# A change to a kernel

A Trainium2 kernel in Tile for eight cores. Each change is traced through the code before it is run; then its result is given, and at the end why.

## The inputs

From the reference program:

~~~python
kernel_name = 'mk_seq_postln_d1_jaxref_r8_450cb3'
_drawn_inputs = setup_float32
def setup_float32(seed: int=0):
    np.random.seed(seed)
    _w = jnp.asarray
    def _L0_attn_setup():
        import jax, jax.numpy as jnp
        import numpy as np
        import math
        EMBED_DIM = 128
        NUM_HEADS = 16
        HEAD_DIM = EMBED_DIM // NUM_HEADS
        key = jax.random.key(0)
        ks = jax.random.split(key, 5)
        B, S, D = (2, 256, EMBED_DIM)
        s = 1.0 / math.sqrt(D)
        x = jax.random.normal(ks[0], (B, S, D), dtype=jnp.float32)
        W_qkv = jax.random.normal(ks[1], (3 * D, D), dtype=jnp.float32) * s
        b_qkv = jax.random.normal(ks[2], (3 * D,), dtype=jnp.float32) * 0.01
        W_out = jax.random.normal(ks[3], (D, D), dtype=jnp.float32) * s
        b_out = jax.random.normal(ks[4], (D,), dtype=jnp.float32) * 0.01
        return {'x': x, 'W_qkv': W_qkv, 'b_qkv': b_qkv, 'W_out': W_out, 'b_out': b_out}
    _L0_attn_in = _L0_attn_setup()
    def _L0_ffn_setup():
        import jax, jax.numpy as jnp
        import numpy as np
        TOP_K = 8
        key = jax.random.key(0)
        ks = jax.random.split(key, 6)
        B, S, D, F, E = (2, 128, 128, 64, 64)
        x = jax.random.normal(ks[0], (B, S, D), dtype=jnp.float32)
        centroids = jax.random.normal(ks[1], (E, D), dtype=jnp.float32) * 0.05
        expert_biases = jnp.zeros((E,), dtype=jnp.float32)
        Ws_up = jax.random.normal(ks[2], (D, F), dtype=jnp.float32) / np.sqrt(D)
        Ws_down = jax.random.normal(ks[3], (F, D), dtype=jnp.float32) / np.sqrt(F)
        W_up = jax.random.normal(ks[4], (E, D, F), dtype=jnp.float32) / np.sqrt(D)
        W_down = jax.random.normal(ks[5], (E, F, D), dtype=jnp.float32) / np.sqrt(F)
        return {'x': x, 'centroids': centroids, 'expert_biases': expert_biases, 'Ws_up': Ws_up, 'Ws_down': Ws_down, 'W_up': W_up, 'W_down': W_down}
    _L0_ffn_in = _L0_ffn_setup()
    _d = {'L0_attn_x': _L0_attn_in['x'], 'L0_attn_W_qkv': _L0_attn_in['W_qkv'], 'L0_attn_b_qkv': _L0_attn_in['b_qkv'], 'L0_attn_W_out': _L0_attn_in['W_out'], 'L0_attn_b_out': _L0_attn_in['b_out'], 'L0_ffn_centroids': _L0_ffn_in['centroids'], 'L0_ffn_expert_biases': _L0_ffn_in['expert_biases'], 'L0_ffn_Ws_up': _L0_ffn_in['Ws_up'], 'L0_ffn_Ws_down': _L0_ffn_in['Ws_down'], 'L0_ffn_W_up': _L0_ffn_in['W_up'], 'L0_ffn_W_down': _L0_ffn_in['W_down']}
    _x0 = _d['L0_attn_x']
    _d['L0_attn_x'] = jax.random.normal(jax.random.fold_in(jax.random.key(0), 1), (4, 1024, 128), dtype=_x0.dtype)
    del _x0
    return _d
def setup_float32(seed=0):
    import zlib
    import numpy as np
    out = dict(_drawn_inputs(seed))
    spreads = {'L0_ffn_expert_biases': (0.0, 0.1)}
    factors = {}
    for name, (base, spread) in spreads.items():
        noise = np.random.default_rng([zlib.crc32(name.encode()), seed]).standard_normal(out[name].shape)
        drawn = base * np.exp(spread * noise) if base else spread * noise
        out[name] = jnp.asarray(drawn.astype(out[name].dtype))
    for name, factor in factors.items():
        out[name] = (out[name] * factor).astype(out[name].dtype)
    return out
def setup_inputs():
    return {k: jnp.asarray(v).astype(jnp.bfloat16) for k, v in setup_float32(0).items()}
~~~

## The kernel

This version passes the check below. Parts that the changes do not touch are left out, as marked.

~~~python
from collections import deque
from itertools import chain
import numpy as np
import ml_dtypes
import concourse.bass as bass
import concourse.tile as tile
from concourse import mybir
from concourse.masks import make_identity
BF = mybir.dt.bfloat16
F32 = mybir.dt.float32
ACTF = mybir.ActivationFunctionType
ALU = mybir.AluOpType
AX = mybir.AxisListType
ET = mybir.EngineType
S = 1024
H = 16
E = 64
NQ = 512
GROUPS = [(0, 256), (256, 128), (384, 128)]
NA = 384
MOE_ORDER = {ET.Activation}
DIST = [1e9] * H
KD = 12
KF = 25
DIAG_SHIFT = 48.0
RT8 = float(np.sqrt(8.0))
SAFE = 20.0
def input_shard_spec():
    return {"L0_attn_x": (("core_a", "core_b"), None, None)}
def _bf(a):
    return np.asarray(a, dtype=np.float32).astype(ml_dtypes.bfloat16)
def _tables():
    slopes = 2.0 ** (-0.5 * np.arange(H))
    ct = np.zeros((128, 3, 4), np.float32)
    tabs = np.zeros((128, S + NQ + 64), np.float32)
    u = np.arange(S)
    halves = (((u // 128) * 128).astype(np.float32), (u % 128).astype(np.float32))
    k = np.arange(128)
    d = np.abs(k[:, None] - k[None, :])
    mask = np.zeros((128, H, 128), np.float32)
    for h in range(H):
        t, g = divmod(h, 4)
        b = 32 * g
        v = slopes[h] * np.sqrt(8.0)
        shift = float(_bf(v * DIAG_SHIFT))
        mask[:, h, :] = np.exp(shift / np.sqrt(8.0) - slopes[h] * d)
        pieces = []
        for _ in range(3):
            p = float(_bf(v))
            pieces.append(p)
            v -= p
        ct[b + 8:b + 11, 0, t] = 1.0
        tabs[b:b + 8, S + NQ + 16 * t + h] = 1.0
        ct[b + 11, 0, t] = shift
        ct[b + 24, 0, t] = shift
        for w, sg in ((1, 1.0), (2, -1.0)):
            ct[b + 11, w, t] = -1.0
            ct[b + 24, w, t] = 1.0
        for i, p in enumerate(pieces):
            for j in range(2):
                ct[b + 18 + 2 * i + j, 0, t] = p
                tabs[b + 12 + 2 * i + j, :S] = halves[j]
                tabs[b + 18 + 2 * i + j, S:S + NQ] = -halves[j][:NQ]
                for w, sg in ((1, 1.0), (2, -1.0)):
                    ct[b + 12 + 2 * i + j, w, t] = sg * p
    pt = np.zeros((8, 128, 256), np.float32)
    for core in range(8):
        if core % 2 == 0:
            pt[core, :, :128] = np.eye(128)
        else:
            pt[core, :, 128:] = np.eye(128)[:, ::-1]
    return ct, _bf(tabs), _bf(mask), _bf(pt)
def _segments(q0, q1, hp):
    segs = []
    dist = max(DIST[hp], DIST[hp + 1])
    for kb in range(8):
        a = max(q0, int(max(-1e6, 128 * kb - dist)))
        b = min(q1, int(min(1e6, 128 * kb + 128 + dist)))
        if a >= b:
            continue
        cuts = sorted({a, b} | {x for x in (128 * kb, 128 * kb + 128) if a < x < b})
        for p, q in zip(cuts, cuts[1:]):
            kind = "m" if q <= 128 * kb else ("p" if p >= 128 * kb + 128 else "d")
            segs.append((kb, p, q, kind))
    return segs
def _units(segs, width=512):
    units, cur, used = [], [], 0
    for kb, a, b, kind in segs:
        while a < b:
            n = min(width - used, b - a)
            if n > 0:
                cur.append((kb, a, a + n, kind, used))
                used += n
                a += n
            if used == width:
                units.append((cur, used))
                cur, used = [], 0
    if cur:
        units.append((cur, used))
    return units
def kernel(tc, ins, outs):
# ... lines 102 to 112 left out
    cw_d = [nc.dram_tensor(f"cw_scratch{g}", [2, 32, n], BF) for g, (_, n) in enumerate(GROUPS[:-1])]
    with (
        tc.sbuf_pool(name="const", bufs=1) as cst,
        tc.sbuf_pool(name="work", bufs=2) as wk,
        tc.psum_pool(name="psS", bufs=3) as psS,
        tc.psum_pool(name="psO", bufs=1) as psO,
        tc.psum_pool(name="psM", bufs=1) as psM,
    ):
        def st(shape, dt, name):
            return cst.tile(shape, dt, name=name)
        xs = st([128, 8, 128], BF, "xs")
        pt = st([128, 256], BF, "pt")
        wq = st([128, 3, 128], BF, "wq")
        idb = st([128, 128], BF, "idb")
        ctab = st([128, 3, 4], F32, "ctab")
        tabs = st([128, S + NQ + 64], BF, "tabs")
        bcol = st([128, 2], BF, "bcol")
        idpad = st([128, 4, 128], BF, "idpad")
        mask = st([128, H, 128], BF, "mask")
        wo = st([128, 128], BF, "wo")
        bvc = st([128, 1], BF, "bvc")
# ... lines 134 to 160 left out
        nc.sync.dma_start(out=wd[:], in_=ins["L0_ffn_W_down"].rearrange("(i two) f d -> (two f) i d", two=2))
        wpad = st([128, 2, 4, 128], BF, "wpad")
        nc.vector.memset(wpad[:], 0.0)
        nc.vector.memset(idpad[:], 0.0)
        nc.vector.tensor_copy(
            idpad[:].rearrange("p t (g m) -> p (t g) m", m=32)[:, :, 0:8], idb[:].rearrange("p (h m) -> p h m", m=8)
        )
        vaug = st([128, 8, H, 32], BF, "vaug")
        nc.gpsimd.memset(vaug[:, 0:4], 1.0)
        nc.gpsimd.memset(vaug[:, 4:8], 1.0)
        nhalf = st([128, 4], F32, "nhalf")
        nc.gpsimd.memset(nhalf[:], -0.5)
        onev = st([16, 1], BF, "onev")
        nc.gpsimd.memset(onev[:], 1.0)
        flag = st([1, 1], mybir.dt.int32, "flag")
        sqq = st([128, 4, NQ], BF, "sqq")
        sqk = st([128, 4, S], BF, "sqk")
        warm = st([1, 8], F32, "warm")
        nc.vector.memset(warm[:], 0.0)
        idf = st([128, 128], F32, "idf")
        pf = st([128, 128], F32, "pf")
        cvec = st([128, 3, 4], F32, "cvec")
        xT = st([128, S], BF, "xT")
        qT = st([128, 2, 4, NQ], BF, "qT")
        kT = st([128, 4, S], BF, "kT")
        wvo = st([128, 2, 128], BF, "wvo")
        x1 = st([128, 4, 128], F32, "x1")
        x1T = st([128, NQ], F32, "x1T")
        x1b = st([128, NQ], BF, "x1b")
        cwT = st([64, NQ], BF, "cwT")
        res = st([128, 4, 128], BF, "res")
        sel = st([64, E, 64], BF, "sel")
        cenT = st([128, 64], F32, "cenT")
        biasb = st([128, 128], F32, "biasb")
        cwb = [st([128, 32, n], BF, f"cwb{g}") for g, (_, n) in enumerate(GROUPS[:-1])]
        at = [st([128, n // 128, H, 8], BF, f"at{g}") for g, (_, n) in enumerate(GROUPS)]
        osb = [st([128, 4, n], F32, f"osb{g}") for g, (_, n) in enumerate(GROUPS)]
        def s_tile(name):
            return psS.tile([128, 2, 512], F32, name=name, tag="S")
        sus = []
        for g, (c0, n) in enumerate(GROUPS):
            for t in range(4):
                ua = _units(_segments(c0, c0 + n, 4 * t))
                ub = _units(_segments(c0, c0 + n, 4 * t + 2))
                m = max(len(ua), len(ub))
                for i in range(m):
                    sus.append((g, t, [u[i] if i < len(u) else None for u in (ua, ub)], i == 0, i == m - 1))
        first = {}
        lastu = {}
        for i, (g, t, us, _, _) in enumerate(sus):
            for hh in range(2):
                if us[hh] is not None:
                    lastu[(g, t, hh)] = i
        def scores(i):
            g, t, us, _, _ = sus[i]
            tiles = []
            work = [[], []]
            for hh in range(2):
                if us[hh] is None:
                    tiles.append(None)
                    continue
                sp = s_tile("sp")
                tiles.append(sp)
                for kb, a, b, kind, off in us[hh][0]:
                    for e in range(2):
                        work[hh].append((sp[:, e, off:off + b - a], 32 * (2 * hh + e), kb, a, b, kind))
            for j in range(0, max(len(w) for w in work), 2):
                for hh in range(2):
                    for o, r0, kb, a, b, kind in work[hh][j:j + 2]:
                        kk = KD if kind == "d" else KF
                        nc.tensor.matmul(
                            o, lhsT=kT[r0:r0 + kk, t, kb * 128:(kb + 1) * 128],
                            rhs=qT[r0:r0 + kk, 1 if kind == "m" else 0, t, a:b],
                            start=True, stop=True,
                        )
            return tiles
        def exps(i, tiles):
            g, t, us, _, _ = sus[i]
            ps = []
            for hh in range(2):
                if us[hh] is None:
                    ps.append(None)
                    continue
                unit, used = us[hh]
                p = wk.tile([128, 2, 512], BF, name="p", tag="p", bufs=8)
                nc.scalar.activation(p[:, :, 0:used], tiles[hh][:, :, 0:used], ACTF.Exp, scale=float(1.0 / RT8))
                ps.append(p)
            return ps
        def masks(i, ps):
            g, t, us, _, _ = sus[i]
            for hh in range(2):
                if us[hh] is None:
                    continue
                hp = 4 * t + 2 * hh
                p = ps[hh]
                for kb, a, b, kind, off in us[hh][0]:
                    if kind == "d":
                        m0 = a - 128 * kb
                        nc.vector.tensor_mul(
                            p[:, :, off:off + b - a], p[:, :, off:off + b - a], mask[:, hp:hp + 2, m0:m0 + b - a]
                        )
        def exact_attention():
            dist = wk.tile([128, 128], F32, name="dist", tag="dist", bufs=1)
            nc.sync.dma_start(out=dist[:], in_=dist_d[:, :])
            for t in range(4):
                lm = wk.tile([128, 4, 128], F32, name="lm", tag="lm", bufs=1)
                for gi in range(4):
                    slope = 2.0 ** (-0.5 * (4 * t + gi))
                    shift = float(_bf(slope * np.sqrt(8.0) * DIAG_SHIFT)) / RT8
                    nc.vector.tensor_scalar(lm[:, gi, :], dist[:], -slope, shift, op0=ALU.mult, op1=ALU.add)
                for jj in range(4):
                    o = psO.tile([128, 4, 32], F32, name="xo", tag="O")
                    for gi in range(4):
                        r0 = 32 * gi
                        sp = s_tile("xs")
                        for kb in range(8):
                            kk = KD if kb == jj else KF
                            nc.tensor.matmul(
                                sp[:, kb // 4, (kb % 4) * 128:(kb % 4 + 1) * 128],
                                lhsT=qT[r0:r0 + kk, 1 if kb > jj else 0, t, jj * 128:(jj + 1) * 128],
                                rhs=kT[r0:r0 + kk, t, kb * 128:(kb + 1) * 128], start=True, stop=True,
                            )
                        sb = wk.tile([128, 8, 128], F32, name="xsb", tag="xsb", bufs=1)
                        nc.vector.tensor_scalar(
                            sb[:].rearrange("p k n -> p (k n)"), sp[:].rearrange("p a n -> p (a n)"), 1.0 / RT8, None, op0=ALU.mult
                        )
                        nc.vector.tensor_add(sb[:, jj, :], sb[:, jj, :], lm[:, gi, :])
                        mx = wk.tile([128, 1], F32, name="xmx", tag="xmx")
                        nc.vector.tensor_reduce(mx[:], sb[:].rearrange("p k n -> p (k n)"), axis=AX.X, op=ALU.max, negate=True)
                        p = wk.tile([128, 2, 512], BF, name="p", tag="p", bufs=8)
                        pk = p[:].rearrange("p a (k n) -> p (a k) n", n=128)
                        nc.scalar.activation(pk, sb[:], ACTF.Exp, bias=mx[:])
                        tp = psS.tile([128, 8, 128], BF, name="xtp", tag="S")
                        for kb in range(8):
                            nc.tensor.transpose(tp[:, kb, :], pk[:, kb, :], idb[:])
                        p2 = wk.tile([128, 2, 512], BF, name="p", tag="p", bufs=8)
                        p2k = p2[:].rearrange("p a (k n) -> p (a k) n", n=128)
                        nc.vector.tensor_copy(p2k, tp[:])
                        for kb in range(8):
                            nc.tensor.matmul(
                                o[:, gi, :], lhsT=p2k[:, kb, :], rhs=vaug[:, kb, 4 * t + gi, :], start=kb == 0, stop=kb == 7
                            )
                    oc = wk.tile([128, 128], F32, name="xoc", tag="xoc", bufs=1)
                    nc.vector.tensor_copy(oc[:], o[:].rearrange("p h m -> p (h m)"))
                    ot = psM.tile([128, 128], F32, name="xot", tag="M")
                    nc.tensor.transpose(ot[:], oc[:], idf[:])
                    for g, (c0, n) in enumerate(GROUPS):
                        if c0 <= jj * 128 < c0 + n:
                            nc.vector.tensor_copy(osb[g][:, t, jj * 128 - c0:jj * 128 - c0 + 128], ot[:])
            norm_t(0, 0, 2)
            for g in range(len(GROUPS) - 1):
                for _ in fill_post(g):
                    pass
        oacc = {}
        def pvs(i, ps):
            g, t, us, fst, lst = sus[i]
            c0, n = GROUPS[g]
            if fst:
                oacc[0] = psO.tile([128, n], F32, name="o", tag="O")
            o = oacc[0]
            work = [[], []]
            for hh in range(2):
                if us[hh] is None:
                    continue
                merged = []
                for kb, a, b, kind, off in us[hh][0]:
                    if merged and merged[-1][0] == kb and merged[-1][2] == a:
                        merged[-1][2] = b
                    else:
                        merged.append([kb, a, b, off])
                for mi, (kb, a, b, off) in enumerate(merged):
                    last = lastu[(g, t, hh)] == i and mi == len(merged) - 1
                    for e in range(2):
                        work[hh].append((kb, a, b, off, 2 * hh + e, e, last))
            for j in range(0, max(len(w) for w in work), 2):
                for hh in range(2):
                    for kb, a, b, off, gi, e, last in work[hh][j:j + 2]:
                        key = (g, t, gi)
                        nc.tensor.matmul(
                            o[32 * gi:32 * gi + 32, a - c0:b - c0],
                            lhsT=vaug[:, kb, 4 * t + gi, :], rhs=ps[hh][:, e, off:off + b - a],
                            start=key not in first, stop=last, skip_group_check=True,
                            tile_position=(0, 32 * gi),
                        )
                        first[key] = True
            if lst:
                nc.vector.tensor_copy(osb[g][:, t, :], o[:])
        with tc.manual_schedule(engines={ET.PE, ET.Activation, ET.DVE}):
            nc.scalar.activation(warm[:], warm[:], ACTF.Exp)
            wT = psM.tile([128, 3, 128], BF, name="wT", tag="M")
# ... lines 351 to 359 left out
            for half in range(2):
                xp = s_tile("xp")[:, 0, :]
                xps.append(xp)
                for j in range(4):
                    b = half * 4 + j
                    o = xp[:, j * 128:(j + 1) * 128]
                    nc.tensor.matmul(o, lhsT=xs[:, b, :], rhs=pt[:, 0:128], start=True, stop=False)
                    nc.tensor.matmul(o, lhsT=xs[:, 7 - b, :], rhs=pt[:, 128:256], start=False, stop=True)
                if half == 0:
                    nc.vector.tensor_copy(xT[:, 0:256], xps[0][:, 0:256])
                    nc.vector.tensor_copy(xT[:, 256:512], xps[0][:, 256:512])
                    bp = psO.tile([128, 4, 2], F32, name="bp", tag="O")
                    for t in range(4):
                        nc.tensor.matmul(bp[:, t, :], lhsT=idpad[:, t, :], rhs=bcol[:], start=True, stop=True)
                    for w, a in ((0, 1), (1, 0), (2, 0)):
                        nc.vector.tensor_add(cvec[:, w, :], ctab[:, w, :], bp[:, :, a])
                    k0 = s_tile("k0")
                    for c in (0, 256):
                        nc.tensor.matmul(k0[:, 0, c:c + 256], lhsT=wpad[:, 1, 0, :], rhs=xT[:, c:c + 256], start=True, stop=True)
                        nc.tensor.matmul(k0[:, 1, c:c + 256], lhsT=wpad[:, 0, 0, :], rhs=xT[:, c:c + 256], start=True, stop=True)
            nc.scalar.copy(xT[:, 512:1024], xps[1])
            def evac_k(t, ps, c0, a, b):
                nc.vector.scalar_tensor_tensor(
                    kT[:, t, c0 + a:c0 + b], ps[:, a:b], cvec[:, 0, t:t + 1], tabs[:, c0 + a:c0 + b], op0=ALU.add, op1=ALU.add
                )
            def proj_k(t, c0, ps):
                nc.tensor.matmul(ps, lhsT=wpad[:, 1, t, :], rhs=xT[:, c0:c0 + 512], start=True, stop=True)
                evac_k(t, ps, c0, 0, 512)
            def evac_q(t, ps, w, a, b):
                nc.vector.scalar_tensor_tensor(
                    qT[:, w, t, a:b], ps[:, a:b], cvec[:, 1 + w, t:t + 1], tabs[:, S + a:S + b],
                    op0=ALU.add, op1=ALU.add if w == 0 else ALU.subtract,
                )
            def proj_v(half, ps):
                for j in range(4):
                    kb = half * 4 + j
                    nc.tensor.matmul(
                        ps[:, j * 128:(j + 1) * 128], lhsT=xT[:, kb * 128:(kb + 1) * 128], rhs=wvo[:, 0, :], start=True, stop=True
                    )
                nc.vector.tensor_copy(
                    vaug[:, half * 4:half * 4 + 4, :, 0:8], ps.rearrange("p (b h m) -> p b h m", b=4, m=8)
                )
            q0 = k0[:, 1, :]
            evac_k(0, k0[:, 0, :], 0, 0, 256)
            for w in range(2):
                evac_q(0, q0, w, 0, 256)
            tiles = scores(0)
            evac_k(0, k0[:, 0, :], 0, 256, 512)
            m1 = psM.tile([128, 512], F32, name="m1", tag="M")
            proj_v(0, m1[:])
            for w in range(2):
                evac_q(0, q0, w, 256, 512)
            def fill_setup():
                ps = psM.tile([128, 512], F32, name="f", tag="M")
                proj_k(0, 512, ps[:])
                nc.vector.tensor_copy(idf[:], idb[:])
                yield
                ps = psM.tile([128, 512], F32, name="f", tag="M")
                proj_v(1, ps[:])
                yield
                for t in range(1, 4):
                    ps = psM.tile([128, 512], F32, name="f", tag="M")
                    proj_k(t, 0, ps[:])
                    yield
                    ps = psM.tile([128, 512], F32, name="f", tag="M")
                    nc.tensor.matmul(ps[:], lhsT=wpad[:, 0, t, :], rhs=xT[:, 0:512], start=True, stop=True)
                    for w in range(2):
                        evac_q(t, ps[:], w, 0, 512)
                    yield
                    ps = psM.tile([128, 512], F32, name="f", tag="M")
                    proj_k(t, 512, ps[:])
                    yield
                for t in range(4):
                    nc.gpsimd.tensor_mul(sqq[:, t, :], qT[:, 0, t, :], qT[:, 0, t, :])
                    nc.gpsimd.tensor_mul(sqk[:, t, :], kT[:, t, :], kT[:, t, :])
                nc.vector.tensor_add(pf[:], pt[:, 0:128], pt[:, 128:256])
                nc.gpsimd.tensor_copy(sel[:], idb[0:64, 0:64].unsqueeze(2).broadcast_to([64, E, 64]))
                ps = psM.tile([128, 128], BF, name="f", tag="M")
                nc.tensor.transpose(ps[:], wo[:], idb[:])
                nc.vector.tensor_copy(wvo[:, 1, :], ps[:])
                bvr = wk.tile([128, 128], BF, name="bvr", tag="bvr")
                nc.vector.tensor_copy(bvr[:], bvc[:].broadcast_to([128, 128]))
                yield
                ps = psM.tile([128, 128], F32, name="f", tag="M")
                nc.tensor.matmul(ps[:], lhsT=bvr[:], rhs=wvo[:, 1, :], start=True, stop=True)
                nc.vector.tensor_add(biasb[:], ps[:], boutb[:])
                yield
                ps = psM.tile([128, 64], BF, name="f", tag="M")
                nc.tensor.transpose(ps[:], cen[:], idb[0:64, 0:64])
                nc.vector.tensor_copy(cenT[:], ps[:])
                yield
                norm_t(0, 0, 2)
                yield
                yield from guard()
            def guard():
                onesb = tabs[:, S + NQ:].rearrange("p (t h) -> p t h", t=4)
                top = wk.tile([16, 4], F32, name="gtop", tag="gtop")
                for i, sq in enumerate((sqq, sqk[:, :, 0:512], sqk[:, :, 512:1024])):
                    ps = psM.tile([16, 512], F32, name="f", tag="M")
                    for t in range(4):
                        nc.tensor.matmul(ps[:], lhsT=onesb[:, t, :], rhs=sq[:, t, :], start=t == 0, stop=t == 3)
                    nc.vector.tensor_reduce(top[:, i:i + 1], ps[:], axis=AX.X, op=ALU.max)
                    yield
                nc.vector.tensor_max(top[:, 1:2], top[:, 1:2], top[:, 2:3])
                nc.vector.tensor_mul(top[:, 3:4], top[:, 0:1], top[:, 1:2])
                ok = wk.tile([16, 1], BF, name="ok", tag="ok")
                nc.vector.tensor_scalar(ok[:], top[:, 3:4], 8.0 * SAFE * SAFE, None, op0=ALU.is_le)
                ps = psM.tile([1, 1], F32, name="f", tag="M")
                nc.tensor.matmul(ps[:], lhsT=ok[:], rhs=onev[:], start=True, stop=True)
                nc.vector.tensor_copy(flag[:], ps[:])
                yield
            def norm_t(g, ta, tb):
                nt = GROUPS[g][1] // 128
                m = tb - ta
                ot = psM.tile([128, nt, m, 128], F32, name="ot", tag="M")
                for t in range(ta, tb):
                    for j in range(nt):
                        nc.tensor.transpose(ot[:, j, t - ta, :], osb[g][:, t, j * 128:(j + 1) * 128], idf[:])
                ov = ot[:].rearrange("p j t (g m) -> p j (t g) m", m=32)
                rden = wk.tile([128, nt, 4 * m, 1], F32, name="rden", tag="rden")
                nc.vector.reciprocal(rden[:], ov[:, :, :, 8:9])
                nc.vector.tensor_mul(
                    at[g][:, :, 4 * ta:4 * tb, :], ov[:, :, :, 0:8], rden[:].broadcast_to([128, nt, 4 * m, 8])
                )
            def fill_post(g):
                c0, n = GROUPS[g]
                nt = n // 128
                j0 = c0 // 128
                norm_t(g, 0 if nt == 1 else 2, 4)
                yield 1
                aT = psM.tile([128, nt, 128], BF, name="aT", tag="M")
                for j in range(nt):
                    nc.tensor.transpose(aT[:, j, :], at[g][:, j].rearrange("p h m -> p (h m)"), idb[:])
                attT = wk.tile([128, nt, 128], BF, name="attT", tag="attT")
                nc.vector.tensor_copy(attT[:], aT[:])
                yield
                z = psM.tile([128, nt, 128], F32, name="z", tag="M")
                for j in range(nt):
                    jj = j0 + j
                    nc.tensor.matmul(z[:, j, :], lhsT=pt[:, 0:128], rhs=xs[:, jj, :], start=True, stop=False)
                    nc.tensor.matmul(z[:, j, :], lhsT=pt[:, 128:256], rhs=xs[:, 7 - jj, :], start=False, stop=False)
                    nc.tensor.matmul(z[:, j, :], lhsT=attT[:, j, :], rhs=wvo[:, 1, :], start=False, stop=True)
                zsb = wk.tile([128, nt, 128], F32, name="zsb", tag="zsb")
                nc.vector.tensor_add(zsb[:], z[:], biasb[:].unsqueeze(1).broadcast_to([128, nt, 128]))
                stats = wk.tile([128, nt, 6], F32, name="stats", tag="stats")
                mv = wk.tile([128, nt, 2], F32, name="mv", tag="mv")
# ... lines 506 to 514 left out
                xt = psM.tile([128, nt, 128], F32, name="xt", tag="M")
# ... lines 516 to 520 left out
                af = psM.tile([128, nt, E], F32, name="af", tag="M")
# ... lines 522 to 525 left out
                bi = wk.tile([128, nt, E], F32, name="bi", tag="bi")
                nc.vector.tensor_add(bi[:], af[:], ebias[:].unsqueeze(1).broadcast_to([128, nt, E]))
                top = wk.tile([128, nt, 8], F32, name="top", tag="top")
                rep = wk.tile([128, nt, E], F32, name="rep", tag="rep")
# ... lines 530 to 534 left out
                msk = wk.tile([128, nt, E], F32, name="msk", tag="msk")
                nc.vector.tensor_tensor(msk[:], rep[:], bi[:], op=ALU.not_equal)
                yield
                sg = wk.tile([128, nt, E], F32, name="sg", tag="sg")
                nc.scalar.activation(sg[:], af[:], ACTF.Tanh, scale=0.5)
                w2 = wk.tile([128, nt, E], F32, name="w2", tag="w2")
                nc.vector.tensor_scalar(sg[:], sg[:], 0.5, 0.5, op0=ALU.mult, op1=ALU.add)
                nc.vector.tensor_mul(w2[:], sg[:], msk[:])
                sm = wk.tile([128, nt, 1], F32, name="sm", tag="sm")
                nc.vector.tensor_reduce(sm[:], w2[:], axis=AX.X, op=ALU.add)
                nc.vector.tensor_scalar(sm[:], sm[:], 1e-8, None, op0=ALU.add)
                nc.vector.reciprocal(sm[:], sm[:])
                cw = wk.tile([128, nt, E], BF, name="cw", tag="cw")
                nc.vector.tensor_mul(cw[:], w2[:], sm[:].broadcast_to([128, nt, E]))
                yield 2
                cT = psM.tile([64, nt, 128], BF, name="cT", tag="M")
                for j in range(nt):
                    nc.tensor.transpose(cT[:, j, :], cw[:, j, :], idb[:])
                nc.vector.tensor_copy(cwT[:, c0:c0 + n], cT[:].rearrange("p j q -> p (j q)"))
                if g < len(GROUPS) - 1:
                    nc.sync.dma_start(out=cw_d[g][:, :, :].rearrange("two i n -> i two n"), in_=cwT[:, c0:c0 + n])
                    for e2 in range(2):
                        nc.sync.dma_start(
                            out=cwb[g][64 * e2:64 * e2 + 64].rearrange("p i n -> p (i n)"),
                            in_=cw_d[g][e2].rearrange("i n -> (i n)").unsqueeze(0).partition_broadcast(64),
                        )
                yield
            def rstd_of(mv, nt):
                vpe = wk.tile([128, nt], F32, name="vpe", tag="vpe")
                nc.vector.tensor_scalar(vpe[:], mv[:, :, 1], 1e-5, None, op0=ALU.add)
                rstd = wk.tile([128, nt], F32, name="rstd", tag="rstd")
                nc.gpsimd.tensor_tensor(rstd[:], vpe[:], nhalf[:, 0:nt], op=ALU.pow)
                return rstd
            fill = fill_setup()
            pend = deque()
            def retire():
                i, ps = pend.popleft()
                pvs(i, ps)
                if i + 1 == len(sus) or sus[i + 1][0] != sus[i][0]:
                    return fill_post(sus[i][0])
                return iter(())
            more = None
            for i in range(len(sus)):
                ps = exps(i, tiles)
                if len(pend) == 2:
                    fill = chain(fill, retire())
                more = next(fill, None) if more != 2 else 1
                if i + 1 < len(sus):
                    tiles = scores(i + 1)
                if more == 1:
                    more = next(fill, None)
                masks(i, ps)
                pend.append((i, ps))
            last = [retire() for _ in range(len(pend))][-1]
            for _ in fill:
                pass
            fill = last
        safe = nc.values_load(flag[:], min_val=0, max_val=16)
        with tc.If(safe < 16):
            exact_attention()
        with tc.manual_schedule(engines=MOE_ORDER):
            def norm_out(dn, j0, nt):
                stats = wk.tile([128, nt, 6], F32, name="stats2", tag="stats2")
                mv = wk.tile([128, nt, 2], F32, name="mv2", tag="mv2")
                for j in range(nt):
                    nc.vector.bn_stats(stats[:, j, :], dn[:, j, :])
                    nc.vector.bn_aggr(mv[:, j, :], stats[:, j, :])
                rstd = rstd_of(mv, nt)
                yield
                for j in range(nt):
                    nc.vector.tensor_scalar(
                        res[:, j0 + j, :], dn[:, j, :], mv[:, j, 0:1], rstd[:, j:j + 1], op0=ALU.subtract, op1=ALU.mult
                    )
            lastg = len(GROUPS) - 1
            mu = [(0, u) for u in range(8)] + [(1, 0), (1, 1)] + [(2, u) for u in range(4)] + [(1, 2), (1, 3)]
            dn_a = psO.tile([128, NA], F32, name="dna", tag="O")
            dn_b = {}
            def shared(g0, c0, n):
                sh = s_tile("sh")[0:64, 0, 0:n]
                nc.tensor.matmul(sh, lhsT=wsu[:], rhs=x1b[:, c0:c0 + n], start=True, stop=True)
                shs = wk.tile([64, n], BF, name=f"shs{g0}", tag=f"shs{g0}", bufs=1)
                nc.scalar.activation(shs[:], sh, ACTF.Silu)
                return shs
            def up(k):
# ... lines 619 to 628 left out
                hs = wk.tile([128, npu, n], BF, name="hs", tag="hs", bufs=5)
                nc.scalar.activation(hs[:], uv, ACTF.Silu)
                return hs
            def gate(k, hs):
# ... lines 633 to 635 left out
                gs = wk.tile([128, npu, n], BF, name="gs", tag="gs", bufs=4)
# ... lines 637 to 664 left out
            def fill_out(g):
                c0, n = GROUPS[g]
                ds = wk.tile([128, n], F32, name="dsa", tag="dsa", bufs=2)
                nc.vector.tensor_add(ds[:], dn_a[:, c0:c0 + n], x1T[:, c0:c0 + n])
                yield
                dt = s_tile("dta")[:, 0, 0:n].rearrange("p (j d) -> p j d", d=128)
                for j in range(n // 128):
                    nc.tensor.transpose(dt[:, j, :], ds[:, j * 128:(j + 1) * 128], idf[:])
                yield from norm_out(dt, c0 // 128, n // 128)
                send(g)
                yield
            def open_b(shs):
                dn = psM.tile([128, 1, 128], F32, name="dnb", tag="M")
                nc.tensor.matmul(dn[:, 0, :], lhsT=pf[:], rhs=x1[:, NA // 128, :], start=True, stop=False, skip_group_check=True)
                nc.tensor.matmul(dn[:, 0, :], lhsT=shs[:], rhs=wsd[:], start=False, stop=False, skip_group_check=True)
                dn_b[0] = dn
            def moe(fill):
                hold = 0
                def step():
                    nonlocal hold
                    if hold:
                        hold = 0
                    else:
                        with tc.high_priority():
                            hold = next(fill, None) == 2
# ... lines 690 to 697 left out
                def fill_out_b():
                    yield from norm_out(dn_b[0], NA // 128, 1)
                    send(lastg)
                    yield
                def finish():
                    nonlocal outs_
                    k, gs = prev.popleft()
                    down(k, gs)
                    g = mu[k][0]
                    left[g] -= 1
                    if left[g] == 0:
                        outs_ = chain(outs_, fill_out_b() if g == lastg else fill_out(g))
# ... lines 710 to 732 left out
            def send(k):
                ev, (c0, n) = every[k], GROUPS[k]
                cc.remote_dma_broadcast_einops(
                    ev[:], res[:].rearrange("p j d -> p (j d)")[:, c0:c0 + n],
                    remote_sem=cc.sems[k], repeat="R p f -> S p R f",
                )
            def store(cc, k):
                ev, (c0, n) = every[k], GROUPS[k]
                cc.wait_inc(cc.sems[k], 16, acquire=[ev[:]])
                for j in range(n // 128):
                    jj = c0 // 128 + j
                    for hf in range(2):
                        dj = jj if hf == 0 else 3 - jj
                        src = ev[:, :, j * 128:(j + 1) * 128].rearrange("p (b hf) d -> p b hf d", hf=2)
                        (nc.sync if hf == 0 else nc.scalar).dma_start(out=o4[:, :, hf, dj, :], in_=src[:, :, hf, :])
# ... lines 748 to 753 left out
~~~

## The check

Each version is built for the chip and then run in the instruction-level simulator with its race detector on. The run must end, and the outputs must be finite and agree with the reference within bounds. A version can fail by a data race, a semaphore race, a deadlock, NaN or inf, wrong values, a read of memory that it has not written, or a refusal by the build. The simulator fills memory that was never written with NaN and refuses most reads of bytes that still belong to an earlier tile. Tile gives a tile its slot at its first write; tiles of one tag take their slots in the order in which the code first writes them, while other ready work may be reordered; a deadlock over slots is found when the kernel is built. The race detector takes semaphore waits and drains, with what follows from them, as order. Queue order serves between TensorE's matmuls and transposes, except in the row-tile case below; on another engine it does not order a compute instruction's write after an earlier compute instruction's read, whatever the distance. It also counts as data races, when nothing orders them, two engines on one PSUM bank and 32-partition quadrant, reads included; two matmuls from different row tiles of one tiling mode into one bank and quadrant; and two Pool instructions in which different Q7 cores both read or both write the same 16 partitions, the cores being counted from each operand's start partition. A wait on an engine's compute instruction covers its earlier compute instructions. Most reads of SBUF or PSUM bytes last written under another tensor's name are refused, padding included.

## Change 1, to the kernel above

~~~diff
--- before.py
+++ after.py
@@ -19,12 +19,16 @@
 GROUPS = [(0, 256), (256, 128), (384, 128)]
 NA = 384
 MOE_ORDER = {ET.Activation}
-DIST = [1e9] * H
-KD = 12
-KF = 25
-DIAG_SHIFT = 48.0
+KD = 8
+KF = 20
 RT8 = float(np.sqrt(8.0))
-SAFE = 20.0
+SHIFT = 16.0
+SMAX = 66.0
+DEN_LO = float(np.exp(-8.0 - SHIFT))
+DEN_HI = float(np.exp(80.0))
+DIST = [(SMAX + 8.0 + 24.0) * 2.0 ** (0.5 * h) for h in range(H)]
+NB = 6
+TORD = (3, 2, 1, 0)
 def input_shard_spec():
     return {"L0_attn_x": (("core_a", "core_b"), None, None)}
 def _bf(a):
@@ -32,7 +36,7 @@
 def _tables():
     slopes = 2.0 ** (-0.5 * np.arange(H))
     ct = np.zeros((128, 3, 4), np.float32)
-    tabs = np.zeros((128, S + NQ + 64), np.float32)
+    tabs = np.zeros((128, S + NQ + 2 * NB), np.float32)
     u = np.arange(S)
     halves = (((u // 128) * 128).astype(np.float32), (u % 128).astype(np.float32))
     k = np.arange(128)
@@ -42,27 +46,18 @@
         t, g = divmod(h, 4)
         b = 32 * g
         v = slopes[h] * np.sqrt(8.0)
-        shift = float(_bf(v * DIAG_SHIFT))
-        mask[:, h, :] = np.exp(shift / np.sqrt(8.0) - slopes[h] * d)
-        pieces = []
-        for _ in range(3):
+        mask[:, h, :] = np.exp(-slopes[h] * d)
+        if h < NB:
+            tabs[b:b + 8, S + NQ + NB * t + h] = 1.0
+        for i in range(3):
             p = float(_bf(v))
-            pieces.append(p)
             v -= p
-        ct[b + 8:b + 11, 0, t] = 1.0
-        tabs[b:b + 8, S + NQ + 16 * t + h] = 1.0
-        ct[b + 11, 0, t] = shift
-        ct[b + 24, 0, t] = shift
-        for w, sg in ((1, 1.0), (2, -1.0)):
-            ct[b + 11, w, t] = -1.0
-            ct[b + 24, w, t] = 1.0
-        for i, p in enumerate(pieces):
             for j in range(2):
-                ct[b + 18 + 2 * i + j, 0, t] = p
-                tabs[b + 12 + 2 * i + j, :S] = halves[j]
-                tabs[b + 18 + 2 * i + j, S:S + NQ] = -halves[j][:NQ]
+                ct[b + 14 + 2 * i + j, 0, t] = p
+                tabs[b + 8 + 2 * i + j, :S] = halves[j]
+                tabs[b + 14 + 2 * i + j, S:S + NQ] = -halves[j][:NQ]
                 for w, sg in ((1, 1.0), (2, -1.0)):
-                    ct[b + 12 + 2 * i + j, w, t] = sg * p
+                    ct[b + 8 + 2 * i + j, w, t] = sg * p
     pt = np.zeros((8, 128, 256), np.float32)
     for core in range(8):
         if core % 2 == 0:
@@ -125,7 +120,7 @@
         wq = st([128, 3, 128], BF, "wq")
         idb = st([128, 128], BF, "idb")
         ctab = st([128, 3, 4], F32, "ctab")
-        tabs = st([128, S + NQ + 64], BF, "tabs")
+        tabs = st([128, S + NQ + 2 * NB], BF, "tabs")
         bcol = st([128, 2], BF, "bcol")
         idpad = st([128, 4, 128], BF, "idpad")
         mask = st([128, H, 128], BF, "mask")
@@ -170,11 +165,16 @@
         nc.gpsimd.memset(vaug[:, 4:8], 1.0)
         nhalf = st([128, 4], F32, "nhalf")
         nc.gpsimd.memset(nhalf[:], -0.5)
-        onev = st([16, 1], BF, "onev")
+        onev = st([128, 1], BF, "onev")
         nc.gpsimd.memset(onev[:], 1.0)
+        nshift = st([128, 1], F32, "nshift")
+        nc.gpsimd.memset(nshift[:], -SHIFT)
+        attT2 = st([128, 1, 128], BF, "attT2")
+        okn = st([NB, 1], BF, "okn")
+        dens = st([128, 4, H, 1], F32, "dens")
         flag = st([1, 1], mybir.dt.int32, "flag")
-        sqq = st([128, 4, NQ], BF, "sqq")
-        sqk = st([128, 4, S], BF, "sqk")
+        sqq = st([128, 2, NQ], BF, "sqq")
+        sqk = st([128, 2, S], BF, "sqk")
         warm = st([1, 8], F32, "warm")
         nc.vector.memset(warm[:], 0.0)
         idf = st([128, 128], F32, "idf")
@@ -199,7 +199,7 @@
             return psS.tile([128, 2, 512], F32, name=name, tag="S")
         sus = []
         for g, (c0, n) in enumerate(GROUPS):
-            for t in range(4):
+            for t in TORD:
                 ua = _units(_segments(c0, c0 + n, 4 * t))
                 ub = _units(_segments(c0, c0 + n, 4 * t + 2))
                 m = max(len(ua), len(ub))
@@ -243,7 +243,7 @@
                     continue
                 unit, used = us[hh]
                 p = wk.tile([128, 2, 512], BF, name="p", tag="p", bufs=8)
-                nc.scalar.activation(p[:, :, 0:used], tiles[hh][:, :, 0:used], ACTF.Exp, scale=float(1.0 / RT8))
+                nc.scalar.activation(p[:, :, 0:used], tiles[hh][:, :, 0:used], ACTF.Exp, bias=nshift[:], scale=float(1.0 / RT8))
                 ps.append(p)
             return ps
         def masks(i, ps):
@@ -266,8 +266,7 @@
                 lm = wk.tile([128, 4, 128], F32, name="lm", tag="lm", bufs=1)
                 for gi in range(4):
                     slope = 2.0 ** (-0.5 * (4 * t + gi))
-                    shift = float(_bf(slope * np.sqrt(8.0) * DIAG_SHIFT)) / RT8
-                    nc.vector.tensor_scalar(lm[:, gi, :], dist[:], -slope, shift, op0=ALU.mult, op1=ALU.add)
+                    nc.vector.tensor_scalar(lm[:, gi, :], dist[:], -slope, None, op0=ALU.mult)
                 for jj in range(4):
                     o = psO.tile([128, 4, 32], F32, name="xo", tag="O")
                     for gi in range(4):
@@ -307,10 +306,13 @@
                     for g, (c0, n) in enumerate(GROUPS):
                         if c0 <= jj * 128 < c0 + n:
                             nc.vector.tensor_copy(osb[g][:, t, jj * 128 - c0:jj * 128 - c0 + 128], ot[:])
-            norm_t(0, 0, 2)
+            norm_t(0, 2, 4)
             for g in range(len(GROUPS) - 1):
                 for _ in fill_post(g):
                     pass
+            norm_t(2, 1, 4)
+            for _ in pre_post(2):
+                pass
         oacc = {}
         def pvs(i, ps):
             g, t, us, fst, lst = sus[i]
@@ -375,8 +377,8 @@
                         nc.vector.tensor_add(cvec[:, w, :], ctab[:, w, :], bp[:, :, a])
                     k0 = s_tile("k0")
                     for c in (0, 256):
-                        nc.tensor.matmul(k0[:, 0, c:c + 256], lhsT=wpad[:, 1, 0, :], rhs=xT[:, c:c + 256], start=True, stop=True)
-                        nc.tensor.matmul(k0[:, 1, c:c + 256], lhsT=wpad[:, 0, 0, :], rhs=xT[:, c:c + 256], start=True, stop=True)
+                        nc.tensor.matmul(k0[:, 0, c:c + 256], lhsT=wpad[:, 1, TORD[0], :], rhs=xT[:, c:c + 256], start=True, stop=True)
+                        nc.tensor.matmul(k0[:, 1, c:c + 256], lhsT=wpad[:, 0, TORD[0], :], rhs=xT[:, c:c + 256], start=True, stop=True)
             nc.scalar.copy(xT[:, 512:1024], xps[1])
             def evac_k(t, ps, c0, a, b):
                 nc.vector.scalar_tensor_tensor(
@@ -400,24 +402,24 @@
                     vaug[:, half * 4:half * 4 + 4, :, 0:8], ps.rearrange("p (b h m) -> p b h m", b=4, m=8)
                 )
             q0 = k0[:, 1, :]
-            evac_k(0, k0[:, 0, :], 0, 0, 256)
+            evac_k(TORD[0], k0[:, 0, :], 0, 0, 256)
             for w in range(2):
-                evac_q(0, q0, w, 0, 256)
+                evac_q(TORD[0], q0, w, 0, 256)
             tiles = scores(0)
-            evac_k(0, k0[:, 0, :], 0, 256, 512)
+            evac_k(TORD[0], k0[:, 0, :], 0, 256, 512)
             m1 = psM.tile([128, 512], F32, name="m1", tag="M")
             proj_v(0, m1[:])
             for w in range(2):
-                evac_q(0, q0, w, 256, 512)
+                evac_q(TORD[0], q0, w, 256, 512)
             def fill_setup():
                 ps = psM.tile([128, 512], F32, name="f", tag="M")
-                proj_k(0, 512, ps[:])
+                proj_k(TORD[0], 512, ps[:])
                 nc.vector.tensor_copy(idf[:], idb[:])
                 yield
                 ps = psM.tile([128, 512], F32, name="f", tag="M")
                 proj_v(1, ps[:])
                 yield
-                for t in range(1, 4):
+                for t in TORD[1:]:
                     ps = psM.tile([128, 512], F32, name="f", tag="M")
                     proj_k(t, 0, ps[:])
                     yield
@@ -429,7 +431,7 @@
                     ps = psM.tile([128, 512], F32, name="f", tag="M")
                     proj_k(t, 512, ps[:])
                     yield
-                for t in range(4):
+                for t in range(2):
                     nc.gpsimd.tensor_mul(sqq[:, t, :], qT[:, 0, t, :], qT[:, 0, t, :])
                     nc.gpsimd.tensor_mul(sqk[:, t, :], kT[:, t, :], kT[:, t, :])
                 nc.vector.tensor_add(pf[:], pt[:, 0:128], pt[:, 128:256])
@@ -448,26 +450,34 @@
                 nc.tensor.transpose(ps[:], cen[:], idb[0:64, 0:64])
                 nc.vector.tensor_copy(cenT[:], ps[:])
                 yield
-                norm_t(0, 0, 2)
-                yield
                 yield from guard()
             def guard():
-                onesb = tabs[:, S + NQ:].rearrange("p (t h) -> p t h", t=4)
-                top = wk.tile([16, 4], F32, name="gtop", tag="gtop")
+                onesb = tabs[:, S + NQ:].rearrange("p (t h) -> p t h", t=2)
+                top = wk.tile([NB, 4], F32, name="gtop", tag="gtop")
                 for i, sq in enumerate((sqq, sqk[:, :, 0:512], sqk[:, :, 512:1024])):
-                    ps = psM.tile([16, 512], F32, name="f", tag="M")
-                    for t in range(4):
-                        nc.tensor.matmul(ps[:], lhsT=onesb[:, t, :], rhs=sq[:, t, :], start=t == 0, stop=t == 3)
+                    ps = psM.tile([NB, 512], F32, name="f", tag="M")
+                    for t in range(2):
+                        nc.tensor.matmul(ps[:], lhsT=onesb[:, t, :], rhs=sq[:, t, :], start=t == 0, stop=t == 1)
                     nc.vector.tensor_reduce(top[:, i:i + 1], ps[:], axis=AX.X, op=ALU.max)
                     yield
                 nc.vector.tensor_max(top[:, 1:2], top[:, 1:2], top[:, 2:3])
                 nc.vector.tensor_mul(top[:, 3:4], top[:, 0:1], top[:, 1:2])
-                ok = wk.tile([16, 1], BF, name="ok", tag="ok")
-                nc.vector.tensor_scalar(ok[:], top[:, 3:4], 8.0 * SAFE * SAFE, None, op0=ALU.is_le)
+                nc.vector.tensor_scalar(okn[:], top[:, 3:4], 8.0 * SMAX * SMAX, None, op0=ALU.is_le)
+            def check():
+                dv = dens[:].rearrange("p j h o -> p (j h o)")
+                lo = wk.tile([128, 4 * H], F32, name="lo", tag="lo", bufs=1)
+                nc.vector.tensor_scalar(lo[:], dv, DEN_LO, None, op0=ALU.is_ge)
+                both = wk.tile([128, 4 * H], F32, name="both", tag="both", bufs=1)
+                cnt = wk.tile([128, 1], F32, name="cnt", tag="cnt", bufs=1)
+                nc.vector.scalar_tensor_tensor(
+                    both[:], dv, DEN_HI, lo[:], op0=ALU.is_le, op1=ALU.mult, accum_out=cnt[:]
+                )
+                cntb = wk.tile([128, 1], BF, name="cntb", tag="cntb", bufs=1)
+                nc.vector.tensor_copy(cntb[:], cnt[:])
                 ps = psM.tile([1, 1], F32, name="f", tag="M")
-                nc.tensor.matmul(ps[:], lhsT=ok[:], rhs=onev[:], start=True, stop=True)
+                nc.tensor.matmul(ps[:], lhsT=okn[:], rhs=onev[0:NB], start=True, stop=False)
+                nc.tensor.matmul(ps[:], lhsT=cntb[:], rhs=onev[:], start=False, stop=True)
                 nc.vector.tensor_copy(flag[:], ps[:])
-                yield
             def norm_t(g, ta, tb):
                 nt = GROUPS[g][1] // 128
                 m = tb - ta
@@ -478,21 +488,35 @@
                 ov = ot[:].rearrange("p j t (g m) -> p j (t g) m", m=32)
                 rden = wk.tile([128, nt, 4 * m, 1], F32, name="rden", tag="rden")
                 nc.vector.reciprocal(rden[:], ov[:, :, :, 8:9])
+                j0 = GROUPS[g][0] // 128
+                nc.vector.tensor_copy(dens[:, j0:j0 + nt, 4 * ta:4 * tb, :], ov[:, :, :, 8:9])
                 nc.vector.tensor_mul(
                     at[g][:, :, 4 * ta:4 * tb, :], ov[:, :, :, 0:8], rden[:].broadcast_to([128, nt, 4 * m, 8])
                 )
+            def norm_step(g, t):
+                norm_t(g, t, 4)
+                yield
+            def pre_post(g):
+                nt = GROUPS[g][1] // 128
+                norm_t(g, 0, {0: 2, 1: 4, 2: 1}[g])
+                if g == 2:
+                    check()
+                yield 1
+                aT = psM.tile([128, nt, 128], BF, name="aT", tag="M")
+                for j in range(nt):
+                    nc.tensor.transpose(aT[:, j, :], at[g][:, j].rearrange("p h m -> p (h m)"), idb[:])
+                attT = attT2 if g == 2 else wk.tile([128, nt, 128], BF, name="attT", tag="attT")
+                nc.vector.tensor_copy(attT[:], aT[:])
+                return attT
             def fill_post(g):
                 c0, n = GROUPS[g]
                 nt = n // 128
                 j0 = c0 // 128
-                norm_t(g, 0 if nt == 1 else 2, 4)
-                yield 1
-                aT = psM.tile([128, nt, 128], BF, name="aT", tag="M")
-                for j in range(nt):
-                    nc.tensor.transpose(aT[:, j, :], at[g][:, j].rearrange("p h m -> p (h m)"), idb[:])
-                attT = wk.tile([128, nt, 128], BF, name="attT", tag="attT")
-                nc.vector.tensor_copy(attT[:], aT[:])
-                yield
+                if g == 2:
+                    attT = attT2
+                else:
+                    attT = yield from pre_post(g)
+                    yield
                 z = psM.tile([128, nt, 128], F32, name="z", tag="M")
                 for j in range(nt):
                     jj = j0 + j
@@ -551,14 +575,17 @@
                 for j in range(nt):
                     nc.tensor.transpose(cT[:, j, :], cw[:, j, :], idb[:])
                 nc.vector.tensor_copy(cwT[:, c0:c0 + n], cT[:].rearrange("p j q -> p (j q)"))
-                if g < len(GROUPS) - 1:
+                if g == 0:
+                    spread(g)
+                yield
+            def spread(g):
+                    c0, n = GROUPS[g]
                     nc.sync.dma_start(out=cw_d[g][:, :, :].rearrange("two i n -> i two n"), in_=cwT[:, c0:c0 + n])
                     for e2 in range(2):
                         nc.sync.dma_start(
                             out=cwb[g][64 * e2:64 * e2 + 64].rearrange("p i n -> p (i n)"),
                             in_=cw_d[g][e2].rearrange("i n -> (i n)").unsqueeze(0).partition_broadcast(64),
                         )
-                yield
             def rstd_of(mv, nt):
                 vpe = wk.tile([128, nt], F32, name="vpe", tag="vpe")
                 nc.vector.tensor_scalar(vpe[:], mv[:, :, 1], 1e-5, None, op0=ALU.add)
@@ -570,8 +597,11 @@
             def retire():
                 i, ps = pend.popleft()
                 pvs(i, ps)
-                if i + 1 == len(sus) or sus[i + 1][0] != sus[i][0]:
-                    return fill_post(sus[i][0])
+                g, t, _, _, lst = sus[i]
+                if lst and (g, t) in ((0, 2), (2, 1)):
+                    return norm_step(g, t)
+                if lst and t == TORD[-1] and g < 2:
+                    return fill_post(g)
                 return iter(())
             more = None
             for i in range(len(sus)):
@@ -585,14 +615,18 @@
                     more = next(fill, None)
                 masks(i, ps)
                 pend.append((i, ps))
-            last = [retire() for _ in range(len(pend))][-1]
+            while pend:
+                fill = chain(fill, retire())
             for _ in fill:
                 pass
-            fill = last
-        safe = nc.values_load(flag[:], min_val=0, max_val=16)
-        with tc.If(safe < 16):
+            for _ in pre_post(2):
+                pass
+            fill = fill_post(2)
+        safe = nc.values_load(flag[:], min_val=0, max_val=128 * 4 * H + NB)
+        with tc.If(safe < 128 * 4 * H + NB):
             exact_attention()
         with tc.manual_schedule(engines=MOE_ORDER):
+            spread(1)
             def norm_out(dn, j0, nt):
                 stats = wk.tile([128, nt, 6], F32, name="stats2", tag="stats2")
                 mv = wk.tile([128, nt, 2], F32, name="mv2", tag="mv2")
~~~

### Trace

1. The diff, hunk by hunk.
- Constants: `KD = 8`, `KF = 20`, finite `DIST`, `NB = 6`, `TORD = (3, 2, 1, 0)`, new `SHIFT`, `SMAX`, `DEN_LO`, `DEN_HI`.
- `_tables`: bias rows move to 8–13 and 14–19, the shift rows go, the guard columns shrink to 12.
- Tiles: `tabs` is narrower, `onev` has 128 rows, `sqq` and `sqk` are halved; new `nshift`, `attT2`, `okn`, `dens`.
- `sus` uses `TORD`; `exps` takes a bias.
- `exact_attention`: `lm` without shift, tail changed.
- Projections: `TORD[0]` first, then `TORD[1:]`.
- `guard` is cut to heads 0–5; new `check`; `norm_t` also writes `dens`; new `norm_step` and `pre_post`.
- `spread` is split out of `fill_post`; g 1 is sent after the If.
- `retire`, the loop tail, the flag bound 8198.

2. Bias rows. kT gets `ct[b + 14 + 2 * i + j, 0, t] = p` and `tabs[b + 8 + 2 * i + j, :S] = halves[j]`. qT gets `sg * p` in rows 8–13 and `-halves` in 14–19. For w = 0 the product is p·k − p·q, negative for kind "p", where q > k. For w = 1, `ALU.subtract` turns the table to +halves and sg is −1, giving p·q − p·k for kind "m". Rows 0–19 are exactly `KF`, and kind "d" takes rows 0–7 with `mask = exp(-slope d)`. Both kinds get the same −16 through `nshift`, which cancels in the normalisation. `nshift` is F32 [128, 1], memset on Pool before use. The exact path adds `-slope * dist` on the diagonal. All agree.

3. Guard columns. Head h has t = h // 4 and column 6t + h: 0–3 for t = 0, and 10, 11 for t = 1. The view `(t h)` with t = 2 gives t = 1 columns 6–11, so heads 4 and 5 sit at h = 4, 5. Output partitions 0–5 each hold one head; `okn` is [6, 1] and fully written. `sqq[:, 0:2]` covers these heads. All rows of qT and kT are evacuated, so zero weights meet finite numbers.

4. Truncation. Pair (0,1) has dist 138.6, (2,3) 277.2, (4,5) 554.4, (6,7) 1108.7. Does any head without a guard lose keys? Distances stay under 1024, so only heads 0–5 are cut, exactly `NB`. Dropped terms are at most exp(66 − 98 − 16), against a denominator of at least exp(−24): ratio exp(−24). The bound holds.

5. Segments by hand. g 0, t 0, hh 0: kb 0 and kb 1 cover 0–256, kb 2 covers 117–256, kb 3 covers 245–256; 662 columns, two units (512 and 150). hh 1 totals 940, two units. t 1: hh 0 totals 1494 (three units), hh 1 2048 (four), so `us[0]` is None in the last. `scores`, `exps`, `masks` and `pvs` all test for None, and `max(len(w))` takes an empty list. Each score slice stays in its 512-column bank, and `0:used` is written without gaps. Odd bf16 starts such as 149 are multiples of the element size, which is all the Trainium skill asks in its SBUF operand alignment rule.

6. Accumulation in `o`. g 1, t 0, hh 0 begins with kb 0, columns 256–266, so `start=True` covers 10 of 128 columns; kb 1 follows with `start=False` over all 128. Do columns 10–127 add to the previous t's sum in the same bank? The Trainium skill's PSUM page says that the first matmul's flag clears the whole 2 KiB bank on the written quadrants, and a later matmul overwrites where the bit is clear. Each gi has its own quadrant (M = 32), so the clear cannot harm a neighbour. Columns 0–9 add, 10–127 overwrite. kb 2, the diagonal block, covers every column, so none stays unwritten when `osb` is copied.

7. Setup timing. sus of g 0: 4, 4, 4, 2. Fill step 1 (i = 0) makes kT of t 3, second half; `scores(2)` at i = 1 is the first to read it. Steps 3, 4, 5 make t 2: `scores(4)` at i = 3 comes after step 4, `scores(6)` at i = 5 after step 5. t 1 takes steps 6–8, read at i = 7. t 0 takes 9–11, read at i = 11. `proj_v(1)` is step 2, read by `pvs(2)` at i = 4. `scores(0)` uses t = 3 with `TORD[0]` weights in k0. Every read follows its write in code order.

8. Normalisation coverage. g 0: `norm_step(0, 2)` does t 2–3, `pre_post(0)` t 0–1. g 1: all four at once. g 2: t 1–3, then t 0. The j indices are 0–1, 2, 3, so `dens` is full before `check()`. The `ot` sizes are 512, 512, 512, 384 and 128 floats, at most one bank. `norm_step(0, 2)` is chained when t 2 retires, with `osb` of t 3 and 2 copied. `idf` comes from fill step 1.

9. Psum slot M has one buffer. During the loop only `fill` takes it, in chain order. After the loop `while pend` emits both `pvs`, the rest of `fill` runs, then `pre_post(2)`. No generator is left holding a tile when the next one starts. `retire()` runs `pvs` when the chain is built, so `osb` precedes its reader. `fill_post(2)` has not begun at the If, so no tile crosses it half used.

10. `check`. `lo`, `both`, `cnt` are F32 in SBUF on VectorE. With a summing accumulator each row counts 64, exact in bf16; 128·64 + 6 = 8198 equals the bound. What if the accumulator combined otherwise? The Trainium skill does not say how this form reduces; a smaller count would take `exact_attention`, which gives the same result. The two matmuls into [1, 1] have K = 6 and K = 128, both at row 0 with different tile heights, so they are not different row tiles of one mode. First start, then stop: order on TensorE suffices. The operands `okn`/`onev[0:NB]` and `cntb`/`onev` match in partitions.

11. Exact path. It rewrites `osb`, then norms g 0 (2–4, then 0–2), g 1, and g 2 (1–4, then 0–1), and `pre_post(2)` rewrites `attT2`. `flag` is rewritten there after `values_load`; Tile orders it. `spread(0)` runs again inside, and `spread(1)` after the If reads the final `cwT[:, 256:384]`. `fill_post(2)` reads `attT2`, [128, 1, 128] for nt = 1.

12. Expert phase. `fill_post(2)` now has two fewer steps, so its products come no later; `next(fill, None)` tolerates an early end. The callers in `moe`, `gate` and `down` are partly left out and are not guessed at. `cwb[1]` is written by `spread(1)` before any code that could read it. SBUF shrinks by 6 KiB in the squares and grows by under 2 KiB.

13. Data. q and k rows are 8 nearly standard normals; |q||k|/√8 is near 10, below 66. Diagonal scores rarely go below −5, so denominators exceed exp(−24) and the exponentials, near e^−16, remain normal bf16 numbers.

14. Weighing. No fault was found. The riskiest new access is the partial-column start in `o`, closed by the whole-bank clear of step 6; next is `accum_out` on `scalar_tensor_tensor`, which the builder might dislike. The forecast is a pass.

Verdict before the run: it passes the check (chance of passing: 80 in 100).

### Result

The version passed the check.

## Why change 1 passed

A near version read memory that it had not written, or went out of bounds:

~~~text
concourse.bass_interp.WorkerFailure: Worker process crashed during simulation: 1 (exit code 1), 2 (exit code 1), 3 (exit code 1), 4 (exit code 1), 5 (exit code 1), 6 (exit code 1), 7 (exit code 1), 8 (exit code 1)
Worker 1 raised RuntimeError: Attempt to read data for sbuf tensor kT_176 (id: 41) accessed memory that's uninitialized
(The other workers' errors are in this exception's `raised`, and on stderr.)
~~~

From that version to this one (the hunks that bear on the fault; 4 others are left out):

~~~diff
--- before.py
+++ after.py
@@ -29,4 +29,5 @@
 DIST = [(SMAX + 8.0 + 24.0) * 2.0 ** (0.5 * h) for h in range(H)]
 NB = 6
+TORD = (3, 2, 1, 0)
 def input_shard_spec():
     return {"L0_attn_x": (("core_a", "core_b"), None, None)}
@@ -199,5 +200,5 @@
         sus = []
         for g, (c0, n) in enumerate(GROUPS):
-            for t in range(4):
+            for t in TORD:
                 ua = _units(_segments(c0, c0 + n, 4 * t))
                 ub = _units(_segments(c0, c0 + n, 4 * t + 2))
@@ -377,6 +378,6 @@
                     k0 = s_tile("k0")
                     for c in (0, 256):
-                        nc.tensor.matmul(k0[:, 0, c:c + 256], lhsT=wpad[:, 1, 0, :], rhs=xT[:, c:c + 256], start=True, stop=True)
-                        nc.tensor.matmul(k0[:, 1, c:c + 256], lhsT=wpad[:, 0, 0, :], rhs=xT[:, c:c + 256], start=True, stop=True)
+                        nc.tensor.matmul(k0[:, 0, c:c + 256], lhsT=wpad[:, 1, TORD[0], :], rhs=xT[:, c:c + 256], start=True, stop=True)
+                        nc.tensor.matmul(k0[:, 1, c:c + 256], lhsT=wpad[:, 0, TORD[0], :], rhs=xT[:, c:c + 256], start=True, stop=True)
             nc.scalar.copy(xT[:, 512:1024], xps[1])
             def evac_k(t, ps, c0, a, b):
@@ -402,16 +403,16 @@
                 )
             q0 = k0[:, 1, :]
-            evac_k(0, k0[:, 0, :], 0, 0, 256)
+            evac_k(TORD[0], k0[:, 0, :], 0, 0, 256)
             for w in range(2):
-                evac_q(0, q0, w, 0, 256)
+                evac_q(TORD[0], q0, w, 0, 256)
             tiles = scores(0)
-            evac_k(0, k0[:, 0, :], 0, 256, 512)
+            evac_k(TORD[0], k0[:, 0, :], 0, 256, 512)
             m1 = psM.tile([128, 512], F32, name="m1", tag="M")
             proj_v(0, m1[:])
             for w in range(2):
-                evac_q(0, q0, w, 256, 512)
+                evac_q(TORD[0], q0, w, 256, 512)
             def fill_setup():
                 ps = psM.tile([128, 512], F32, name="f", tag="M")
-                proj_k(0, 512, ps[:])
+                proj_k(TORD[0], 512, ps[:])
                 nc.vector.tensor_copy(idf[:], idb[:])
                 yield
@@ -419,5 +420,5 @@
                 proj_v(1, ps[:])
                 yield
-                for t in range(1, 4):
+                for t in TORD[1:]:
                     ps = psM.tile([128, 512], F32, name="f", tag="M")
                     proj_k(t, 0, ps[:])
~~~

The weakest place is the code order of the setup generator's steps and the score units. `fill_setup` yields one step per loop trip, and each head group's `kT` and `qT` must be written before `scores(i + 1)` reads them.

With `DIST` at 1e9 every group of the first 256 queries made 4 units, so the second group's first unit, `scores(4)`, came after fill step 4. The finite `DIST` cuts t 0 to 2 units (662 and 940 columns).

The near version kept `for t in range(4)`: its t 1 began at `scores(2)`, issued in trip i = 1 after steps 1 and 2 only, while `proj_k(1, 0, ...)` is step 3. That fits the refused read of `kT_176`; the message names the tensor, not the instruction, so the unit is likely.

`TORD = (3, 2, 1, 0)`, used in `sus`, the k0 projections, the evacuations and `TORD[1:]`, puts the short group last. The counts become 4, 4, 4, 2, so the groups begin at units 4, 8 and 12, after steps 4, 8 and 12. Their first key half and queries are steps 3–4, 6–7 and 9–10. The second halves, steps 5, 8 and 11, also precede their readers.

The rule, that an unwritten read can be refused, comes from the message.

On a chip. No chip run of this version is shown, and a pass in the simulator leaves that open.

The trace in hindsight. The forecast was right. Step 7 decided it: it set each group's fill steps against the unit that first reads them, which is where the near version broke. Recounted, its pairs hold, as do step 5's 662, 940 and 1494 columns, step 6's 10-column start and step 8's bank sizes. Step 14 ranked the partial-column start and `accum_out` as riskiest, though the near version's fault lay in step 7's order. The pass settles both doubts for the checker; it does not show which branch of `tc.If` ran, so step 11's exact path may not have been run. Step 12 touches left-out lines of `moe`, `gate` and `down`, and says so.

To carry over. When a change shortens some units of a loop that also advances a generator one step per trip, recount for each group which generator step writes its operands and which trip first reads them.
